# A change to a kernel

A Trainium2 kernel in raw Bass. Each change is traced through the code before it is run; then its result is given, and at the end why.

## The inputs

From the reference program:

~~~python
kernel_name = 'mk_metaformer_d2_conv_nhwc768_r4_8c67d3'
~~~

The reference program's inputs, by name, type and shape:

~~~text
x: float32 [1, 16, 16, 192]
L0_conv_w_qkv: float32 [192, 576]
L0_conv_b_qkv: float32 [576]
L0_conv_w_o: float32 [192, 192]
L0_conv_b_o: float32 [192]
L0_conv_rel_pos_h: float32 [31, 16]
L0_conv_rel_pos_w: float32 [31, 16]
L0_ffn_router_W: float32 [8, 192]
L0_ffn_gate_W_0: float32 [432, 192]
L0_ffn_gate_W_1: float32 [528, 192]
L0_ffn_gate_W_2: float32 [624, 192]
L0_ffn_gate_W_3: float32 [752, 192]
L0_ffn_gate_W_4: float32 [896, 192]
L0_ffn_gate_W_5: float32 [1088, 192]
L0_ffn_gate_W_6: float32 [1312, 192]
L0_ffn_gate_W_7: float32 [1584, 192]
L0_ffn_up_W_0: float32 [432, 192]
L0_ffn_up_W_1: float32 [528, 192]
L0_ffn_up_W_2: float32 [624, 192]
L0_ffn_up_W_3: float32 [752, 192]
L0_ffn_up_W_4: float32 [896, 192]
L0_ffn_up_W_5: float32 [1088, 192]
L0_ffn_up_W_6: float32 [1312, 192]
L0_ffn_up_W_7: float32 [1584, 192]
L0_ffn_down_W_0: float32 [192, 432]
L0_ffn_down_W_1: float32 [192, 528]
L0_ffn_down_W_2: float32 [192, 624]
L0_ffn_down_W_3: float32 [192, 752]
L0_ffn_down_W_4: float32 [192, 896]
L0_ffn_down_W_5: float32 [192, 1088]
L0_ffn_down_W_6: float32 [192, 1312]
L0_ffn_down_W_7: float32 [192, 1584]
L1_conv_qkv_w: float32 [576, 192]
L1_conv_qkv_b: float32 [576]
L1_conv_proj_w: float32 [192, 192]
L1_conv_proj_b: float32 [192]
L1_ffn_gate_w: float32 [8, 192]
L1_ffn_gate_b: float32 [8]
L1_ffn_w1: float32 [8, 768, 192]
L1_ffn_b1: float32 [8, 768]
L1_ffn_w2: float32 [8, 192, 768]
L1_ffn_b2: float32 [8, 192]
~~~

## The kernel

This version passes the check below. Parts that the changes do not touch are left out, as marked.

~~~python
from contextlib import ExitStack
import concourse.bass as bass
import numpy as np
from concourse import mybir
P = 128
F32 = mybir.dt.float32
F32R = mybir.dt.float32r
BF16 = mybir.dt.bfloat16
ALU = mybir.AluOpType
ACT = mybir.ActivationFunctionType
AX_X = mybir.AxisListType.X
TOK = 256
TT = TOK // P
GRID = 16
C = 192
CL = C - P
CH = C // 2
HEADS = 12
HD = C // HEADS
SLOT = 32
HB = P // SLOT
HG = HEADS // HB
QK = HG * P
SCALE = float(HD) ** -0.5
SLOTS = 96
PASSES = -(-TOK // SLOTS)
JOBS = 2 * TOK // SLOTS
RING = 4
DEPTH = 4
LAG = (2, 1)
TRING = 6
WEIGH_AFTER = (5, 9)
REL = 2 * GRID - 1
REL_W = GRID - 1 + P
E = 8
HID0 = [432, 528, 624, 752, 896, 1088, 1312, 1584]
HID1 = 4 * C
BANK = 512
# ... lines 39 to 41 left out
TILES1 = HID1 // P
SIZE1 = HID1 + HID1 // 2 + TILES1 * C
W_Q, W_K, W_V, W_OUT, W_ROUTER = 0, QK, 2 * QK, 2 * QK + C, 2 * QK + 2 * C
W_END = W_ROUTER + E
B_V, B_O, B_GATE = 0, C, 2 * C
B_END = B_GATE + E
C_QK = 3 * P + 4 + E
CONST_W = C_QK + 2 * 2 * HG
SCRATCH = HG * TOK * 3 + (HB + TRING - 3) * TT * TOK
KEEP_START, KEEP_SCORES, KEEP_ROUTE, KEEP_PLACE, KEEP_NORM = 12, (10, 7), 15, 3, 16
LN_EPS = [1e-6, 1e-5, 1e-6, 1e-5]
def metaformer_kernel(nc, x_in, weights, params, rel_in, const_in, experts0, experts1,
                      bias1_in, bias2_in, out):
    with ExitStack() as ctx:
        def sb(name, shape, dtype=F32):
            return ctx.enter_context(nc.sbuf_tensor(name, [P] + shape, dtype))
        def sem(name):
            return ctx.enter_context(nc.semaphore(name))
        w0 = sb("w0", [OFF0[E]])
        att = sb("att", [2, W_END])
        par = sb("par", [2, B_END])
        rel_t = sb("rel_t", [2, REL_W])
        const = sb("const", [CONST_W])
        ident, upper = const[:, 0:P], const[:, P:2 * P]
# ... lines 66 to 83 left out
        q_round, q_parts, k_hi, k_lo, rel_hi, rel_lo = (parts[:, i] for i in range(6))
        scratch = sb("scratch", [SCRATCH])
        used = [0]
        def carve(n):
            used[0] += n
            return scratch[:, used[0] - n:used[0]]
        qT = carve(HG * TOK).rearrange("p (g t) -> p g t", g=HG)
        v1 = sb("v1", [TT, HEADS, SLOT])
# ... lines 92 to 97 left out
        kT, relT = (probsT_room[:, (i + TRING - 4) * HG * TOK:(i + TRING - 3) * HG * TOK].rearrange("p (g t) -> p g t", g=HG)
                    for i in range(2))
# ... lines 100 to 114 left out
        def carve_w0(*shape):
            n = int(np.prod(shape))
            used_w0[0] += n
            names = "abc"[:len(shape)]
            return w0[:, used_w0[0] - n:used_w0[0]].rearrange(f"p ({' '.join(names)}) -> p {' '.join(names)}", **dict(zip(names, shape)))
        JOB_ROOMS = 2
# ... lines 121 to 138 left out
        job_regs = ctx.enter_context(nc.sbuf_tensor("job_regs", [1, 1 + JOBS], mybir.dt.int32))
# ... lines 140 to 142 left out
        counts = ctx.enter_context(nc.sbuf_tensor("counts", [1, E + 1], mybir.dt.int32))
# ... lines 144 to 148 left out
        ranked = sb("ranked", [TT, E])
        mask = sb("mask", [TT, E], BF16)
        router_sum = sb("router_sum", [E])
        red = sb("red", [6, TT])
        neg_top, total, top, rank_top = (red[:, i] for i in range(4))
        tmp = sb("tmp", [TT, E])
        combT = oT[:, 0, :]
        bank = [ctx.enter_context(nc.psum_tensor(f"bank{i}", [P, BANK], F32)) for i in range(8)]
        x_landed, const_landed, par_landed, rel_landed = (sem(s) for s in ("x_landed", "const_landed", "par_landed", "rel_landed"))
        att_landed = [sem(f"att_landed{i}") for i in range(2)]
        rest_landed = sem("rest_landed")
        e0_landed = [sem(f"e0_landed{i}") for i in range(E)]
        e1_landed = [sem(f"e1_landed{i}") for i in range(E)]
        bias_landed = sem("bias_landed")
        ones_set, zeros_set = sem("ones_set"), sem("zeros_set")
        vec_step = sem("vec_step")
        stats_ready, rstd_ready, xn_ready = sem("stats_ready"), sem("rstd_ready"), sem("xn_ready")
        xnT_psum, xnT_act, xnT_vec = sem("xnT_psum"), sem("xnT_act"), sem("xnT_vec")
        q_psum, k_psum, v_psum, rel_psum = sem("q_psum"), sem("k_psum"), sem("v_psum"), sem("rel_psum")
        q_ready, q_rounded, q_split = sem("q_ready"), sem("q_rounded"), sem("q_split")
        k_ready, k_rounded, k_split, v_ready = sem("k_ready"), sem("k_rounded"), sem("k_split"), sem("v_ready")
        rel_half, rel_ready, rel_rounded, rel_split = sem("rel_half"), sem("rel_ready"), sem("rel_rounded"), sem("rel_split")
        scores_psum, max_ready, probs_ready = sem("scores_psum"), sem("max_ready"), sem("probs_ready")
        probsT_psum, probsT_vec, probsT_act = sem("probsT_psum"), sem("probsT_vec"), sem("probsT_act")
# ... lines 173 to 187 left out
        def stream_sems(name):
            return {s: sem(f"{s}_{name}") for s in
                    ("up_psum", "silu_ready", "hidden_vec", "hidden_act", "hidden_used", "y_ready", "combined")}
# ... lines 191 to 205 left out
        def hidden_by_act(layer, n):
            return layer == 1 and n % 2 == 1
        def hidden_counts(layer, n):
            act = n // 2 if layer == 1 else 0
            return n - act, act
        def wait_hidden(eng, layer, sems, n):
            vec, act = hidden_counts(layer, n + 1)
            if hidden_by_act(layer, n):
                eng.wait_ge(sems["hidden_act"], act)
            else:
                eng.wait_ge(sems["hidden_vec"], vec)
        def up_bank(n):
            return bank[n % DEPTH][:, 0:2 * SLOTS].rearrange("p (u s) -> p u s", u=2)
        PAIR_AT = ((0, 0), (0, 1), (1, 0), (2, 0))
        OVER_CHOSEN = 1 + 2 * TT
        OVER_X = 4
        def weightedT_bank(pair):
            return bank[(7, 6, 7, 7)[pair]]
        def y_bank(e):
            return bank[5 + e % 2]
        PICK_JOB_AT, GATHER_JOB_AT, COPY_JOB_AT = (4, 1), (5, 2), (6, 0)
        def xn_count(n):
            return TT * (n + 1 + (n + 1) // 2)
        def largest_count(eng):
            eng.wait_ge(counts_ready, 1)
            return eng.value_load(counts[0:1, E:E + 1], min_val=0, max_val=TOK)
        def extra_passes(eng, most, body, skipped, i=1):
            for e in range(E):
                n = eng.value_load(counts[0:1, e:e + 1], min_val=0, max_val=TOK)
                with eng.If(n > i * SLOTS):
                    body(i, e)
                with eng.Else():
                    for s, k in skipped(i, e):
                        if k:
                            eng.drain().then_inc(s, k)
            if i + 1 < PASSES:
                with eng.If(most > (i + 1) * SLOTS):
                    extra_passes(eng, most, body, skipped, i + 1)
# ... lines 244 to 246 left out
            def rest(k):
                if k == JOBS:
                    otherwise(k)
                    return
                with eng.If(number > k):
                    body(k)
                    rest(k + 1)
                with eng.Else():
                    otherwise(k)
            rest(0)
        def tokens_of(e):
            return (xe_hi[:, e], xe_lo[:, e]) if e < E else (job_xe_hi[:, e - E], job_xe_lo[:, e - E])
        def bias1_of(e, u, t):
            at = u * STEPS1 + t
            return bias1[:, e * TILES1 + at:e * TILES1 + at + 1] if e < E else job_bias[:, e - E, at:at + 1]
        def steps_of(layer, e):
            return range(first_step[layer][e], first_step[layer][e + 1])
        def turned_by_act(n):
            return n % 3 == 2
        def wait_probsT(eng, n):
            if turned_by_act(n):
                eng.wait_ge(probsT_act, (n + 1) // 3)
            else:
                eng.wait_ge(probsT_vec, n + 1 - (n + 1) // 3)
        block = ctx.enter_context(nc.Block())
        @block.sync
        def _(sp):
            sp.dma_start(x[:], x_in.rearrange("(t p) c -> p t c", p=P)).then_inc(x_landed, 16)
            sp.dma_start(const[:], const_in[:, 0:CONST_W]).then_inc(const_landed, 16)
            sp.dma_start(att[0:CH, :, 0:W_V], weights[0][:, :, 0:W_V]).then_inc(att_landed[0], 16)
            sp.dma_start(att[0:CH, :, W_V:W_END], weights[0][:, :, W_V:W_END]).then_inc(rest_landed, 16)
            sp.dma_start(par[:], params).then_inc(par_landed, 16)
            sp.dma_start(rel_t[:], rel_in).then_inc(rel_landed, 16)
            sp.dma_start(onehot[:], const_in[:, CONST_W:CONST_W + TOK]).then_inc(rel_landed, 16)
            sp.dma_start(bias1[:], bias1_in).then_inc(bias_landed, 16)
            sp.dma_start(bias2[0:E, :], bias2_in).then_inc(bias_landed, 16)
            for e in range(E):
                sp.dma_start(w0[:, OFF0[e]:OFF0[e + 1]], experts0[:, OFF0[e]:OFF0[e + 1]]).then_inc(e0_landed[e], 16)
            sp.wait_ge(logit_psum, 1)
            sp.dma_start(att[0:CH], weights[1]).then_inc(att_landed[1], 16)
            sp.wait_ge(q_psum, 2)
            for e in range(E):
                sp.dma_start(w0[:, e * SIZE1:(e + 1) * SIZE1], experts1[:, e]).then_inc(e1_landed[e], 16)
            def load_job(k):
                expert = sp.value_load(job_regs[0:1, 1 + k:2 + k], min_val=0, max_val=E - 1)
                if k >= JOB_ROOMS:
                    sp.wait_ge(main[1]["hidden_used"], first_step[1][E + k - JOB_ROOMS + 1])
                at = job_weights_at[k % JOB_ROOMS]
                sp.dma_start(w0[:, at:at + SIZE1], experts1[:, bass.ds(expert, 1), :].rearrange("p e c -> p (e c)")).then_inc(job_landed[k], 16)
            jobs(sp, load_job, lambda k: None)
            sp.wait_ge(x_ready, 4)
            sp.dma_start(out.rearrange("(t p) c -> p t c", p=P), x[:]).then_inc(out_landed, 16)
            sp.wait_ge(out_landed, 16)
        @block.gpsimd
        def _(pool):
            nc.gpsimd.memset(v1[:, :, :, HD:HD + 1], 1.0).then_inc(ones_set, 1)
            nc.gpsimd.memset(v1[:, :, :, HD + 1:SLOT], 0.0).then_inc(ones_set, 1)
            nc.gpsimd.memset(ones[:], 1.0).then_inc(ones_set, 1)
            pool.wait_ge(ones_set, 3)
            nc.gpsimd.memset(xe_lo[CL:P, :, 0, :], 0.0).then_inc(zeros_set, 1)
            pool.wait_ge(zeros_set, 1)
            nc.gpsimd.memset(xe_lo[0:CL, :, 1, :], 0.0).then_inc(zeros_set, 1)
            pool.wait_ge(zeros_set, 2)
            pool.wait_ge(const_landed, 16)
            for n in range(4):
                pool.wait_ge(stats_ready, n + 1)
                nc.gpsimd.tensor_tensor(rstd[:], var_eps[:], small[:, 0:1].to_broadcast([P, TT]), ALU.pow).then_inc(rstd_ready, 1)
                if n == 2:
                    pool.wait_ge(stats_redone, 1)
                    nc.gpsimd.tensor_tensor(rstd[:], var_eps[:], small[:, 0:1].to_broadcast([P, TT]), ALU.pow).then_inc(rstd_redone, 1)
                if n == 0:
                    pool.wait_ge(rel_landed, 32)
                    nc.gpsimd.tensor_copy(onehot_r[:], onehot[:]).then_inc(ones_set, 1)
                    nc.gpsimd.tensor_copy(ones_b[:], ones[:]).then_inc(ones_set, 1)
                    nc.gpsimd.tensor_copy(upper_b[:], upper).then_inc(ones_set, 1)
                if n % 2 == 0:
                    layer = n // 2
                    for g in range(HG):
                        pool.wait_ge(k_ready, HG * layer + g + 1)
                        pool.wait_ge(k_rounded, HG * layer + g + 1)
                        nc.gpsimd.tensor_tensor(k_lo[:, g], kT[:, g], k_hi[:, g].bitcast(F32), ALU.subtract).then_inc(k_split, 1)
                    if layer == 0:
                        for g in range(HG):
                            pool.wait_ge(rel_ready, 2 * (g + 1))
                            pool.wait_ge(rel_rounded, g + 1)
                            nc.gpsimd.tensor_tensor(rel_lo[:, g], relT[:, g], rel_hi[:, g].bitcast(F32), ALU.subtract).then_inc(rel_split, 1)
                else:
                    layer = n // 2
                    pool.wait_ge(xn_ready, xn_count(n))
                    pool.wait_ge(xn_rounded, layer + 1)
                    nc.gpsimd.tensor_tensor(xn_lo, xn[:], xn_hi.bitcast(F32), ALU.subtract).then_inc(xn_split, 1)
                    if layer == 0:
                        pool.wait_ge(xn_split, 1)
                        pool.wait_ge(xnT_psum, 2)
                        nc.gpsimd.tensor_tensor(acc, x[:], xn[:, :, 0:C], ALU.add).then_inc(acc_ready, 1)
                    pool.wait_ge(place_ready, layer + 1)
                    pool.wait_ge(gate_ready, layer + 1)
                    pool.wait_ge(probsT_psum, (layer + 1) * HEADS)
                    if layer == 1:
                        pool.wait_ge(xn_split, 2)
                        nc.gpsimd.memset(job_xe_lo, 0.0).then_inc(zeros_job, 1)
                        pool.wait_ge(zeros_job, 1)
                    for e in range(E):
                        for t in range(TT):
                            nc.gpsimd.tensor_scalar(weighted[:, t, e, :], places, place[:, t, e:e + 1], gate[:, t, e:e + 1],
                                                    ALU.is_equal, ALU.mult).then_inc(weighted_ready, 1)
        @block.scalar
        def _(act):
            def norm_T(n):
                act.wait_ge(xnT_psum, n + 1)
                nc.scalar.copy(xnT[0:CH, 0, :], bank[6][0:CH, 0:TOK]).then_inc(xnT_act, 1)
                if n == 2:
                    nc.scalar.copy(xnT[0:CH, 1, :], bank[7][0:CH, 0:TOK]).then_inc(xnT_vec, 1)
            def load_table(func):
                nc.scalar.activation(table_of[0:1, :], ones[0:1, 0:1], func)
            def copy_o(layer, g):
                act.wait_ge(o_psum, layer * HEADS + (g + 1) * HB)
                act.wait_ge(q_split, HG * (layer + 1))
                nc.scalar.copy(qT[:, g, :], bank[6 + g % 2][:, 0:TOK]).then_inc(o_copied, 1)
            def copy_weightedT(layer, pair):
                act.wait_ge(weightedT_psum, 4 * layer + pair + 1)
                nc.scalar.copy(weightedT[0:SLOTS, 2 * pair:2 * pair + 2].rearrange("p e t -> p (e t)"),
                               weightedT_bank(pair)[0:SLOTS, :]).then_inc(weightedT_act, 1)
            def stream(layer, sems, ns, main_layer=None):
                for n in ns:
# ... lines 372 to 377 left out
                    elif hidden_by_act(layer, n):
# ... lines 379 to 383 left out
                        ins.then_inc(sems["hidden_act"], 1)
                    if main_layer is not None and (e, t) in PAIR_AT[1::2]:
                        copy_weightedT(layer, PAIR_AT.index((e, t)))
            act.wait_ge(ones_set, 3)
            load_table(ACT.Exp)
            for layer in range(2):
                norm_T(2 * layer)
                act.wait_ge(const_landed, 16)
                act.wait_ge(q_psum, layer + 1)
                order = [(g, which) for which in range(2) for g in range(HG)] if layer == 0 else [(g, which) for g in range(HG) for which in range(2)]
                for g, which in order:
                    part, done = ((qT, q_ready), (q_round, q_rounded))[which]
                    nc.scalar.activation(part[:, g, :], bank[2 + g // 2][:, (g % 2) * TOK:(g % 2 + 1) * TOK], ACT.Identity,
                                         bias=bias_qk[:, layer, g:g + 1]).then_inc(done, 1)
                if layer == 0:
                    act.wait_ge(rel_psum, 1)
                    for half in range(2):
                        rows = relT[:].rearrange("p g (r c) -> p r g c", c=GRID)[:, 8 * half:8 * half + 8]
                        nc.scalar.activation(rows, bank[5 + half][:, 0:HG * P].rearrange("p (r g c) -> p r g c", r=8, g=HG),
                                             ACT.Copy, scale=small[:, 1:2]).then_inc(rel_half, 1)
                for h in range(HEADS + 2):
                    if h < HEADS:
                        head = layer * HEADS + h
                        act.wait_ge(max_ready, head + 1)
                        if head >= HB:
                            act.wait_ge(probsT_psum, head - HB + 1)
                        if h == 0 and layer == 0:
                            act.wait_ge(ones_set, 4)
                        if h == 0 and layer == 1:
                            act.wait_ge(moe_done, TT)
                        for t in range(TT):
# ... lines 415 to 428 left out
                act.wait_ge(oT_psum, 2 * layer + 1)
                nc.scalar.copy(oT[0:CH, 0, :], bank[7][0:CH, 0:TOK]).then_inc(oT_ready, 1)
                act.wait_ge(oT_psum, 2 * layer + 2)
                nc.scalar.copy(oT[0:CH, 1, :], bank[2][0:CH, 0:TOK]).then_inc(oT_ready, 1)
                norm_T(2 * layer + 1)
                for t in range(TT):
# ... lines 435 to 456 left out
        def _(dve):
            steps = [0]
            def step(ins):
                steps[0] += 1
                ins.then_inc(vec_step, 1)
                dve.wait_ge(vec_step, steps[0])
            def tick(ins):
                steps[0] += 1
                ins.then_inc(vec_step, 1)
                return steps[0]
            def norm(n):
# ... lines 468 to 477 left out
                dve.wait_ge(vec_step, done[TT - 1])
                nc.vector.tensor_scalar(var_eps[:], mean_var[:, :, 1], LN_EPS[n], None, ALU.add).then_inc(stats_ready, 1)
                if n % 2 == 1:
                    dve.wait_ge(xnT_psum, n + 1)
                    nc.vector.tensor_copy(xnT[0:CH, 1, :], bank[7][0:CH, 0:TOK]).then_inc(xnT_vec, 1)
                dve.wait_ge(rstd_ready, n + 1)
                for t in range(TT):
# ... lines 485 to 489 left out
                if n == 0:
                    dve.wait_ge(xnT_psum, n + 1)
                    nc.vector.tensor_copy(xnT[0:CH, 1, :], bank[7][0:CH, 0:TOK]).then_inc(xnT_vec, 1)
            def redo_norm():
                for t in range(TT):
                    nc.vector.tensor_tensor(x[:, t, :], acc[:, t], bank[4][:, t * C:(t + 1) * C], ALU.add).then_inc(redo_step, 1)
                for t in range(TT):
                    dve.wait_ge(redo_step, t + 1)
# ... lines 498 to 501 left out
                dve.wait_ge(redo_step, 3 * TT)
                nc.vector.tensor_scalar(var_eps[:], mean_var[:, :, 1], LN_EPS[2], None, ALU.add).then_inc(stats_redone, 1)
                dve.wait_ge(rstd_redone, 1)
                for t in range(TT):
                    nc.vector.tensor_scalar(xn[:, t, 0:C], x[:, t, :], mean_var[:, t, 0:1], rstd[:, t:t + 1],
                                            ALU.subtract, ALU.mult).then_inc(xn_redone, 1)
            def attend(layer):
                dve.wait_ge(k_psum, layer + 1)
                if layer == 1:
                    dve.wait_ge(scores_psum, HEADS)
                for g in range(HG):
                    for part, done in ((k_hi, k_rounded), (kT, k_ready)):
                        nc.vector.tensor_scalar(part[:, g, :], bank[g // 2][:, (g % 2) * TOK:(g % 2 + 1) * TOK],
                                                bias_qk[:, layer, HG + g:HG + g + 1], SCALE,
                                                ALU.add, ALU.mult).then_inc(done, 1)
                for g in range(HG):
                    dve.wait_ge(q_ready, HG * layer + g + 1)
                    dve.wait_ge(q_rounded, HG * layer + g + 1)
                    nc.vector.scalar_tensor_tensor(q_parts[:, g], q_round[:, g].bitcast(F32), small[:, 3:4], qT[:, g],
                                                   ALU.mult, ALU.add).then_inc(q_split, 1)
                    if g == 0:
                        dve.wait_ge(v_psum, layer + 1)
                        dve.wait_ge(par_landed, 16)
                        for t in range(TT):
                            nc.vector.tensor_tensor(v1[:, t, :, 0:HD], bank[4][:, t * C:(t + 1) * C].rearrange("p (h d) -> p h d", d=HD),
                                                    par[:, layer, B_V:B_V + C].rearrange("p (h d) -> p h d", d=HD), ALU.add).then_inc(v_ready, 1)
                if layer == 0:
                    dve.wait_ge(rel_psum, 2)
                    dve.wait_ge(rel_half, 2)
                    for g in range(HG):
                        for half, b in enumerate((7, 3)):
                            cols = relT[:, g, :].rearrange("p (r c) -> p c r", c=GRID)[:, 8 * half:8 * half + 8]
                            new = bank[b][:, 0:HG * P].rearrange("p (c g r) -> p c g r", c=8, g=HG)[:, :, g]
                            nc.vector.scalar_tensor_tensor(cols, new, small[:, 2:3], cols, ALU.mult, ALU.add).then_inc(rel_ready, 1)
                        dve.wait_ge(rel_ready, 2 * (g + 1))
                        nc.vector.tensor_copy(rel_hi[:, g], relT[:, g]).then_inc(rel_rounded, 1)
                for h in range(HEADS + 2):
                    if h < HEADS:
                        dve.wait_ge(scores_psum, layer * HEADS + h + 1)
                        nc.vector.tensor_reduce(neg_max[:, h, :], bank[h % HB][:].rearrange("p (t k) -> p t k", t=TT),
                                                AX_X, ALU.max, negate=True).then_inc(max_ready, 1)
                    if h >= 2 and not turned_by_act(layer * HEADS + h - 2):
                        head = layer * HEADS + h - 2
                        dve.wait_ge(probsT_psum, head + 1)
                        if head % TRING >= TRING - 3:
# ... lines 547 to 551 left out
                def normalise(part, heads):
                    dve.wait_ge(o_turned, 2 * layer + part + 1)
                    n = heads.stop - heads.start
                    for t in range(TT):
                        o = bank[t][:, 0:QK].rearrange("p (h d) -> p h d", d=SLOT)[:, heads]
                        step(nc.vector.reciprocal(o_sum[:, t, heads], o[:, :, HD]))
                        nc.vector.tensor_tensor(o_tok[:, t, HD * heads.start:HD * heads.stop].rearrange("p (h d) -> p h d", d=HD), o[:, :, 0:HD],
                                                o_sum[:, t, heads].unsqueeze(2).to_broadcast([P, n, HD]), ALU.mult).then_inc(o_ready, 1)
                normalise(0, slice(0, 2 * HB))
                dve.wait_ge(router_sum_psum, layer + 1)
# ... lines 562 to 566 left out
                for t in range(TT):
                    nc.vector.tensor_tensor(x[:, t, :], x[:, t, :], bank[4][:, t * C:(t + 1) * C], ALU.add).then_inc(x_added, 1)
            def round_xn(layer):
                dve.wait_ge(xn_ready, xn_count(2 * layer + 1))
                dve.wait_ge(scores_psum, (layer + 1) * HEADS)
                nc.vector.tensor_copy(xn_hi, xn[:]).then_inc(xn_rounded, 1)
            def route(layer):
                dve.wait_ge(logit_psum, layer + 1)
                done = [steps[0]] * TT
                def both(make):
                    for t in range(TT):
                        dve.wait_ge(vec_step, done[t])
                        done[t] = tick(make(t))
# ... lines 580 to 598 left out
                for t in range(TT):
                    dve.wait_ge(vec_step, done[t])
                    nc.vector.scalar_tensor_tensor(mask[:, t], ranked[:, t], rank_top[:, t:t + 1], picks[:, t], ALU.is_equal, ALU.add).then_inc(picked, 1)
                dve.wait_ge(picked, TT * (layer + 1))
                last = nc.vector.tensor_tensor(gate[:], gate[:], mask[:], ALU.mult)
# ... lines 604 to 610 left out
                nc.vector.scalar_tensor_tensor(place[:], bank[4][:, 0:TT * E].rearrange("p (t e) -> p t e", e=E), 1.0, mask[:],
                                               ALU.add, ALU.mult).then_inc(place_ready, 1)
                dve.wait_ge(place_ready, layer + 1)
            def copy_weightedT(layer, pair):
                dve.wait_ge(weightedT_psum, 4 * layer + pair + 1)
                nc.vector.tensor_copy(weightedT[0:SLOTS, 2 * pair:2 * pair + 2].rearrange("p e t -> p (e t)"),
                                      weightedT_bank(pair)[0:SLOTS, :]).then_inc(weightedT_vec, 1)
            def copy_y(sems, e):
                if e >= 2:
                    dve.wait_ge(sems["combined"], e - 1)
                nc.vector.tensor_copy(y_out[0:SLOTS, e % 2, :], y_bank(e)[0:SLOTS, 0:C]).then_inc(sems["y_ready"], 1)
            def stream(layer, sems, ns, end):
                for n in ns:
                    e, t, m = steps_of_layer[layer][n]
                    if not hidden_by_act(layer, n):
                        dve.wait_ge(sems["silu_ready"] if layer == 0 else sems["up_psum"], n + 1)
                        if n >= RING:
                            dve.wait_ge(sems["hidden_used"], n - RING + 1)
# ... lines 629 to 653 left out
            def list_jobs():
                for i in range(PASSES - 1):
                    step(nc.vector.scalar_tensor_tensor(keys[:, i], count[:], float((i + 1) * SLOTS), places[:, i * E:(i + 1) * E],
                                                        ALU.is_gt, ALU.mult))
                every = keys.rearrange("p a b -> p (a b)")
                for k in range(JOBS):
                    step(nc.vector.tensor_reduce(job_key[:, k:k + 1], every, AX_X, ALU.max))
                    step(nc.vector.scalar_tensor_tensor(every, every, job_key[:, k:k + 1], every, ALU.not_equal, ALU.mult))
            def number_jobs():
                step(nc.vector.tensor_scalar(job_base, job_key, float(E), None, ALU.is_gt))
                step(nc.vector.scalar_tensor_tensor(job_expert, job_base, -float(E), job_key, ALU.mult, ALU.add))
                step(nc.vector.tensor_scalar(job_base, job_base, 1.0, float(SLOTS), ALU.add, ALU.mult))
                step(nc.vector.tensor_tensor(job_is, places[:, 0:E].unsqueeze(1).to_broadcast([P, JOBS, E]),
                                             job_expert.unsqueeze(2).to_broadcast([P, JOBS, E]), ALU.is_equal))
                step(nc.vector.tensor_scalar(job_number[:, 1:1 + JOBS], job_key, 0.0, None, ALU.is_gt))
                step(nc.vector.tensor_reduce(job_number[:, 0:1], job_number[:, 1:1 + JOBS], AX_X, ALU.add))
                step(nc.vector.tensor_scalar(job_number[:, 1:1 + JOBS], job_expert, -1.0, 0.0, ALU.add, ALU.max))
                nc.vector.tensor_copy(job_regs[:], job_number[0:1, :]).then_inc(jobs_ready, 1)
            def place_jobs():
                for values, result in ((place, job_place), (gate, job_gate)):
                    product = job_tmp[:, 0:TT * JOBS * E].rearrange("p (t j e) -> p t j e", t=TT, j=JOBS)
                    step(nc.vector.tensor_tensor(product, job_is.unsqueeze(1).to_broadcast([P, TT, JOBS, E]),
                                                 values[:].unsqueeze(2).to_broadcast([P, TT, JOBS, E]), ALU.mult))
                    step(nc.vector.tensor_reduce(result, product, AX_X, ALU.add))
                step(nc.vector.tensor_tensor(job_place, job_place, job_base.unsqueeze(1).to_broadcast([P, TT, JOBS]), ALU.subtract))
                product = job_tmp.rearrange("p (j t e) -> p j t e", j=JOBS, t=TILES1)
                step(nc.vector.tensor_tensor(product, job_is.unsqueeze(2).to_broadcast([P, JOBS, TILES1, E]),
                                             bias1[:].rearrange("p (e t) -> p t e", e=E).unsqueeze(1).to_broadcast([P, JOBS, TILES1, E]), ALU.mult))
                step(nc.vector.tensor_reduce(job_bias, product, AX_X, ALU.add))
            def pick_job(k):
                for t in range(TT):
                    nc.vector.tensor_scalar(job_chosen[:, k, t], places, job_place[:, t, k:k + 1], None, ALU.is_equal).then_inc(job_picked, 1)
                    nc.vector.tensor_scalar(job_weighted[:, k, t], places, job_place[:, t, k:k + 1], job_gate[:, t, k:k + 1],
                                            ALU.is_equal, ALU.mult).then_inc(job_picked, 1)
            def copy_tokens(done, tokens, new_hi, new_lo):
                hi, lo = tokens
                nc.vector.tensor_copy(hi, new_hi).then_inc(done, 1)
                for half in range(2):
                    rows = slice(CL * half, CL * (half + 1))
                    nc.vector.tensor_copy(lo[rows, half], new_lo[rows]).then_inc(done, 1)
            def copy_job(k):
                dve.wait_ge(job_gathered, k + 1)
                if k == 0:
                    dve.wait_ge(zeros_job, 1)
                copy_tokens(job_x, tokens_of(E + k), bank[7][:, 0:SLOTS], bank[7][:, SLOTS:2 * SLOTS])
                nc.vector.tensor_copy(job_weightedT[0:SLOTS, k, :], bank[7][0:SLOTS, TOK:2 * TOK]).then_inc(job_x, 1)
            def extra(i, e):
                done = over_chosen[i]
                nc.vector.tensor_scalar(over_place[:], place[:, :, e], -float(i * SLOTS), None, ALU.add).then_inc(done, 1)
                dve.wait_ge(done, OVER_CHOSEN * e + 1)
                for t in range(TT):
# ... lines 705 to 712 left out
            def skipped(i, e):
                return [(over_chosen[i], OVER_CHOSEN), (over_x[i], OVER_X), (over[i]["hidden_vec"], len(steps_of(0, e))),
                        (over[i]["y_ready"], 1)]
            def experts(layer):
                dve.wait_ge(scores_psum, (layer + 1) * HEADS)
                for batch in range(2):
                    some = slice(4 * batch, 4 * batch + 4)
                    for t in range(TT):
                        nc.vector.tensor_tensor(chosen[:, t, some], places.unsqueeze(1).to_broadcast([P, 4, SLOTS]),
                                                place[:, t, some].unsqueeze(2).to_broadcast([P, 4, SLOTS]), ALU.is_equal).then_inc(chosen_ready, 1)
                step(nc.vector.tensor_copy(count[:], bank[4][:, TT * E:(TT + 1) * E]))
                step(nc.vector.tensor_copy(counts[0:1, 0:E], count[0:1, :]))
# ... lines 725 to 738 left out
                if layer == 0:
                    dve.wait_ge(main[0]["combined"], E)
                    dve.wait_ge(acc_ready, 1)
                    for t in range(TT):
                        nc.vector.tensor_tensor(x[:, t, :], acc[:, t], bank[4][:, t * C:(t + 1) * C], ALU.add).then_inc(moe_done, 1)
                    norm(2)
                    with dve.If(most > SLOTS):
# ... lines 746 to 750 left out
                    def job(k):
                        if k > 0:
                            pick_job(k)
                            copy_job(k)
                        stream(1, main[1], steps_of(1, E + k), "job")
# ... lines 756 to 769 left out
            for t in range(TT):
                nc.vector.tensor_tensor(x[:, t, :], x[:, t, :], bank[4][:, t * C:(t + 1) * C], ALU.add).then_inc(x_ready, 2)
        @block.tensor
        def _(pe):
            def keep_clock(n, b=3):
                pe.wait_ge(ones_set, 3)
                for _ in range(n):
                    nc.tensor.matmul(bank[b][:, 0:P], ones[:], ones[:], start=True, stop=True)
            def norm_T(n):
# ... lines 779 to 793 left out
                pe.wait_ge(xnT_vec, n + 1)
            def project(out_ap, at):
                for half in range(2):
                    last = nc.tensor.matmul(out_ap, att[0:CH, half, at:at + P], xnT[0:CH, half, :], start=half == 0, stop=half == 1)
                return last
            def project_tokens(out_ap, t, cols):
                for half in range(2):
                    last = nc.tensor.matmul(out_ap, xnT[0:CH, half, t * P:(t + 1) * P], att[0:CH, half, cols],
                                            start=half == 0, stop=half == 1)
                return last
# ... lines 804 to 827 left out
            def turn(layer, h):
                head = layer * HEADS + h
                pe.wait_ge(probs_ready, TT * (head + 1))
                if head >= 2:
                    wait_probsT(pe, head - 2)
                for k in range(TT):
                    for t in range(TT):
                        at = k * TOK + t * P
                        last = nc.tensor.transpose(bank[4 + head % 2][:, at:at + P], probs[:, h % HB, t, k * P:(k + 1) * P], ident)
                last.then_inc(probsT_psum, 1)
            def weigh(layer, g):
# ... lines 839 to 842 left out
                    pe.wait_ge(o_copied, HG * layer + g - 1)
                for k in range(TT):
                    for b, head in enumerate(heads):
                        ins = nc.tensor.matmul(bank[6 + g % 2][SLOT * b:SLOT * (b + 1), 0:TOK], v1[:, k, g * HB + b, :],
                                               probsT[:, head % TRING, k, :], start=k == 0, stop=k == TT - 1,
                                               tile_position=(0, SLOT * b))
                        if k == TT - 1:
                            ins.then_inc(o_psum, 1)
            def attend(layer):
                pe.wait_ge(att_landed[layer], 16)
                for g in range(HG):
                    last = project(bank[g // 2][:, (g % 2) * TOK:(g % 2 + 1) * TOK],
                                   W_K + g * P)
                last.then_inc(k_psum, 1)
                for g in range(HG):
                    last = project(bank[2 + g // 2][:, (g % 2) * TOK:(g % 2 + 1) * TOK], W_Q + g * P)
                last.then_inc(q_psum, 1)
                if layer == 0:
                    pe.wait_ge(rest_landed, 16)
                for t in range(TT):
                    last = project_tokens(bank[4][:, t * C:(t + 1) * C], t, slice(W_V, W_V + C))
                last.then_inc(v_psum, 1)
                if layer == 0:
                    pe.wait_ge(rel_landed, 32)
                    pe.wait_ge(q_ready, HG)
                    for axis, banks in enumerate(((5, 6), (7, 3))):
                        order = "p g (r c) -> p r g c" if axis == 0 else "p g (r c) -> p c g r"
                        lines = qT[:].rearrange(order, c=GRID)
                        for i in range(GRID):
                            if (axis, i) == (1, GRID // 2):
                                pe.wait_ge(q_rounded, HG)
                            window = rel_t[:, axis, GRID - 1 - i:GRID - 1 - i + P]
                            at = (i % 8) * HG * GRID
                            last = nc.tensor.matmul(bank[banks[i // 8]][:, at:at + HG * GRID], window, lines[:, i],
                                                    start=True, stop=True)
                        last.then_inc(rel_psum, 1)
                pe.wait_ge(k_ready, HG * (layer + 1))
                pe.wait_ge(ones_set, 4)
                keep_clock(KEEP_SCORES[layer], 1)
                scores(layer, 0)
                pe.wait_ge(q_ready, HG * (layer + 1))
                pe.wait_ge(q_rounded, HG * (layer + 1))
                if layer == 0:
                    pe.wait_ge(rel_ready, 2 * HG)
                scores(layer, 1)
                pe.wait_ge(v_ready, TT * (layer + 1))
                for h in range(HEADS):
                    if h % 2 == 0 and 0 < h and h + 2 < HEADS:
                        scores(layer, h // 2 + 1)
                    turn(layer, h)
# ... lines 893 to 925 left out
            def router(layer):
                for t in range(TT):
                    last = project_tokens(bank[5][:, t * E:(t + 1) * E], t, slice(W_ROUTER, W_ROUTER + E))
                last.then_inc(logit_psum, 1)
                keep_clock(KEEP_ROUTE)
            def places_of(layer):
                pe.wait_ge(picked, TT * (layer + 1))
                pe.wait_ge(ones_set, 6)
                both = mask[:].rearrange("p t e -> p (t e)")
                nc.tensor.matmul(bank[4][:, 0:TT * E], upper_b[:], both, start=True, stop=False, skip_group_check=True)
                nc.tensor.matmul(bank[4][:, E:2 * E], ones_b[:], mask[:, 0], start=False, stop=True, skip_group_check=True)
                for t in range(TT):
                    last = nc.tensor.matmul(bank[4][:, 2 * E:3 * E], ones_b[:], mask[:, t], start=False, stop=t == TT - 1,
                                            skip_group_check=True)
                last.then_inc(place_psum, 1)
                keep_clock(KEEP_PLACE)
            def gather(out_ap, c, tokens, ready=None):
                for i, part in enumerate((xn_hi, xn_lo)):
                    for t in range(TT):
                        if ready is not None and i == 0:
                            pe.wait_ge(chosen_ready, ready + t + 1)
                        last = nc.tensor.matmul(out_ap, part[:, t, c * P:(c + 1) * P], tokens(t),
                                                start=i == 0 and t == 0, stop=i == 1 and t == TT - 1)
                return last
# ... lines 950 to 963 left out
            def down(layer, sems, n, begin):
                e, t, m = steps_of_layer[layer][n]
                if t == 0 and e >= 2:
                    pe.wait_ge(sems["y_ready"], e - 1)
                wait_hidden(pe, layer, sems, n)
                for u in range(layer + 1):
                    at = 3 * HID0[e] + t * C if layer == 0 else HID1 + HID1 // 2 + (t + u * STEPS1) * C
                    ins = nc.tensor.matmul(y_bank(e)[0:SLOTS, 0:C], hidden[0:m, n % RING, u], w0[0:m, begin + at:begin + at + C],
                                           start=t == 0 and u == 0, stop=n + 1 == first_step[layer][e + 1] and u == layer)
                ins.then_inc(sems["hidden_used"], 1)
            def combine(layer, sems, e, turned, first, last):
                pe.wait_ge(sems["y_ready"], e + 1)
                for t in range(TT):
                    ins = nc.tensor.matmul(bank[4][:, t * C:(t + 1) * C], turned[0:SLOTS, t * P:(t + 1) * P], y_out[0:SLOTS, e % 2, :],
                                           start=first and t == 0, stop=last, skip_group_check=True)
                ins.then_inc(sems["combined"], 1)
            def turn_weighted(layer, pair):
                for e in (2 * pair, 2 * pair + 1):
                    pe.wait_ge(weighted_ready, TT * (E * layer + e + 1))
                    for t in range(TT):
                        at = (e % 2) * TOK + t * P
                        last = nc.tensor.transpose(weightedT_bank(pair)[0:SLOTS, at:at + P], weighted[:, t, e, :], ident)
                last.then_inc(weightedT_psum, 1)
            def experts(layer):
# ... lines 988 to 1001 left out
                for n in main_steps[layer]:
# ... lines 1003 to 1007 left out
                    if n == 0 or n == 2:
                        pe.wait_ge(xe_act, 2 * layer + (1 if n == 0 else 2))
                        pe.wait_ge(xe_vec, 4 * layer + (2 if n == 0 else 4))
                    if n >= DEPTH:
                        wait_hidden(pe, layer, sems, n - DEPTH)
# ... lines 1013 to 1071 left out
            def skipped(i, e):
                k = len(steps_of(0, e))
                return [(over_gathered[i], 1), (over[i]["up_psum"], k), (over[i]["hidden_used"], k), (over[i]["combined"], 1)]
            def gather_job(k):
                pe.wait_ge(job_picked, 2 * TT * (k + 1))
                if k == 0:
                    pe.wait_ge(weightedT_act, 4)
                for c in range(2):
                    gather(bank[7][:, c * SLOTS:(c + 1) * SLOTS], c, lambda t: job_chosen[:, k, t])
                for t in range(TT):
                    last = nc.tensor.transpose(bank[7][0:SLOTS, TOK + t * P:TOK + (t + 1) * P], job_weighted[:, k, t], ident)
                last.then_inc(job_gathered, 1)
            def combine_last(e):
                combine(1, main[1], e, weightedT[:, e] if e < E else job_weightedT[:, e - E], False, True)
# ... lines 1086 to 1100 left out
            def second_layer():
                norm_T(2)
                attend(1)
                norm_T(3)
                router(1)
                places_of(1)
                experts(1)
# ... lines 1108 to 1117 left out
    def heads_apart(w):
        w = w.reshape(w.shape[0], HEADS, 1, HD)
        return np.concatenate([w, w], axis=2).reshape(w.shape[0], QK)
    def layer_weights(qkv, w_out, router):
        q, k, v = qkv[:, 0:C], qkv[:, C:2 * C], qkv[:, 2 * C:3 * C]
        both = np.concatenate([heads_apart(q), heads_apart(k), v, w_out, router], axis=1)
        return both.reshape(2, CH, W_END).transpose(1, 0, 2)
    def layer_params(b_qkv, b_out, b_gate):
        rows = np.concatenate([b_qkv[2 * C:3 * C], b_out, b_gate])
        return np.broadcast_to(rows, (P, rows.size))
    def apart_bias(b_qkv):
        return heads_apart(b_qkv[None, 0:2 * C].reshape(2, C)).reshape(2 * HG, P).T
# ... lines 1130 to 1165 left out
def kernel(**inputs):
    import concourse.bacc as bacc
    from concourse.bass_utils import run_bass_kernel_spmd
    nc = bacc.Bacc("TRN2", target_bir_lowering=False, num_devices=1)
    arrays = lay_out(inputs)
    args = [nc.dram_tensor(f"{name}_dram", a.shape, F32, kind="ExternalInput").ap() for name, a in arrays.items()]
    out = nc.dram_tensor("out_dram", (TOK, C), F32, kind="ExternalOutput").ap()
    metaformer_kernel(nc, *args, out)
    result = run_bass_kernel_spmd(nc, [{f"{name}_dram": a for name, a in arrays.items()}], core_ids=[0])
    return result.results[0]["out_dram"].reshape(1, GRID, GRID, C)
~~~

## The check

Each version is built for the chip and then run in the instruction-level simulator with its race detector on. The run must end, and the outputs must be finite and agree with the reference within bounds. A version can fail by a data race, a semaphore race, a deadlock, NaN or inf, wrong values, a read of memory that it has not written, or a refusal by the build. The simulator fills memory that was never written with NaN and refuses most reads of bytes that still belong to an earlier tile.

## Change 1, to the kernel above

~~~diff
--- before.py
+++ after.py
@@ -48,7 +48,7 @@
 C_QK = 3 * P + 4 + E
 CONST_W = C_QK + 2 * 2 * HG
 SCRATCH = HG * TOK * 3 + (HB + TRING - 3) * TT * TOK
-KEEP_START, KEEP_SCORES, KEEP_ROUTE, KEEP_PLACE, KEEP_NORM = 12, (10, 7), 15, 3, 16
+KEEP_START, KEEP_SCORES, KEEP_ROUTE, KEEP_PLACE, KEEP_NORM = 12, (0, 7), 15, 3, 16
 LN_EPS = [1e-6, 1e-5, 1e-6, 1e-5]
 def metaformer_kernel(nc, x_in, weights, params, rel_in, const_in, experts0, experts1,
                       bias1_in, bias2_in, out):
@@ -155,8 +155,7 @@
         combT = oT[:, 0, :]
         bank = [ctx.enter_context(nc.psum_tensor(f"bank{i}", [P, BANK], F32)) for i in range(8)]
         x_landed, const_landed, par_landed, rel_landed = (sem(s) for s in ("x_landed", "const_landed", "par_landed", "rel_landed"))
-        att_landed = [sem(f"att_landed{i}") for i in range(2)]
-        rest_landed = sem("rest_landed")
+        k_landed, q_landed, rest_landed, att_landed = (sem(s) for s in ("k_landed", "q_landed", "rest_landed", "att_landed"))
         e0_landed = [sem(f"e0_landed{i}") for i in range(E)]
         e1_landed = [sem(f"e1_landed{i}") for i in range(E)]
         bias_landed = sem("bias_landed")
@@ -273,17 +272,18 @@
         def _(sp):
             sp.dma_start(x[:], x_in.rearrange("(t p) c -> p t c", p=P)).then_inc(x_landed, 16)
             sp.dma_start(const[:], const_in[:, 0:CONST_W]).then_inc(const_landed, 16)
-            sp.dma_start(att[0:CH, :, 0:W_V], weights[0][:, :, 0:W_V]).then_inc(att_landed[0], 16)
+            sp.dma_start(att[0:CH, :, W_Q:W_K], weights[0][:, :, W_Q:W_K]).then_inc(q_landed, 16)
+            sp.dma_start(att[0:CH, :, W_K:W_V], weights[0][:, :, W_K:W_V]).then_inc(k_landed, 16)
+            sp.dma_start(rel_t[:], rel_in).then_inc(rel_landed, 16)
             sp.dma_start(att[0:CH, :, W_V:W_END], weights[0][:, :, W_V:W_END]).then_inc(rest_landed, 16)
             sp.dma_start(par[:], params).then_inc(par_landed, 16)
-            sp.dma_start(rel_t[:], rel_in).then_inc(rel_landed, 16)
             sp.dma_start(onehot[:], const_in[:, CONST_W:CONST_W + TOK]).then_inc(rel_landed, 16)
             sp.dma_start(bias1[:], bias1_in).then_inc(bias_landed, 16)
             sp.dma_start(bias2[0:E, :], bias2_in).then_inc(bias_landed, 16)
             for e in range(E):
                 sp.dma_start(w0[:, OFF0[e]:OFF0[e + 1]], experts0[:, OFF0[e]:OFF0[e + 1]]).then_inc(e0_landed[e], 16)
             sp.wait_ge(logit_psum, 1)
-            sp.dma_start(att[0:CH], weights[1]).then_inc(att_landed[1], 16)
+            sp.dma_start(att[0:CH], weights[1]).then_inc(att_landed, 16)
             sp.wait_ge(q_psum, 2)
             for e in range(E):
                 sp.dma_start(w0[:, e * SIZE1:(e + 1) * SIZE1], experts1[:, e]).then_inc(e1_landed[e], 16)
@@ -327,7 +327,7 @@
                         nc.gpsimd.tensor_tensor(k_lo[:, g], kT[:, g], k_hi[:, g].bitcast(F32), ALU.subtract).then_inc(k_split, 1)
                     if layer == 0:
                         for g in range(HG):
-                            pool.wait_ge(rel_ready, 2 * (g + 1))
+                            pool.wait_ge(rel_ready, HG + g + 1)
                             pool.wait_ge(rel_rounded, g + 1)
                             nc.gpsimd.tensor_tensor(rel_lo[:, g], relT[:, g], rel_hi[:, g].bitcast(F32), ALU.subtract).then_inc(rel_split, 1)
                 else:
@@ -396,8 +396,8 @@
                     nc.scalar.activation(part[:, g, :], bank[2 + g // 2][:, (g % 2) * TOK:(g % 2 + 1) * TOK], ACT.Identity,
                                          bias=bias_qk[:, layer, g:g + 1]).then_inc(done, 1)
                 if layer == 0:
-                    act.wait_ge(rel_psum, 1)
                     for half in range(2):
+                        act.wait_ge(rel_psum, half + 1)
                         rows = relT[:].rearrange("p g (r c) -> p r g c", c=GRID)[:, 8 * half:8 * half + 8]
                         nc.scalar.activation(rows, bank[5 + half][:, 0:HG * P].rearrange("p (r g c) -> p r g c", r=8, g=HG),
                                              ACT.Copy, scale=small[:, 1:2]).then_inc(rel_half, 1)
@@ -514,27 +514,31 @@
                         nc.vector.tensor_scalar(part[:, g, :], bank[g // 2][:, (g % 2) * TOK:(g % 2 + 1) * TOK],
                                                 bias_qk[:, layer, HG + g:HG + g + 1], SCALE,
                                                 ALU.add, ALU.mult).then_inc(done, 1)
+                def add_v():
+                    dve.wait_ge(v_psum, layer + 1)
+                    dve.wait_ge(par_landed, 16)
+                    for t in range(TT):
+                        nc.vector.tensor_tensor(v1[:, t, :, 0:HD], bank[4][:, t * C:(t + 1) * C].rearrange("p (h d) -> p h d", d=HD),
+                                                par[:, layer, B_V:B_V + C].rearrange("p (h d) -> p h d", d=HD), ALU.add).then_inc(v_ready, 1)
                 for g in range(HG):
                     dve.wait_ge(q_ready, HG * layer + g + 1)
                     dve.wait_ge(q_rounded, HG * layer + g + 1)
                     nc.vector.scalar_tensor_tensor(q_parts[:, g], q_round[:, g].bitcast(F32), small[:, 3:4], qT[:, g],
                                                    ALU.mult, ALU.add).then_inc(q_split, 1)
-                    if g == 0:
-                        dve.wait_ge(v_psum, layer + 1)
-                        dve.wait_ge(par_landed, 16)
-                        for t in range(TT):
-                            nc.vector.tensor_tensor(v1[:, t, :, 0:HD], bank[4][:, t * C:(t + 1) * C].rearrange("p (h d) -> p h d", d=HD),
-                                                    par[:, layer, B_V:B_V + C].rearrange("p (h d) -> p h d", d=HD), ALU.add).then_inc(v_ready, 1)
-                if layer == 0:
-                    dve.wait_ge(rel_psum, 2)
+                    if g == 0 and layer == 1:
+                        add_v()
+                if layer == 0:
                     dve.wait_ge(rel_half, 2)
-                    for g in range(HG):
-                        for half, b in enumerate((7, 3)):
+                    for half, b in enumerate((7, 3)):
+                        dve.wait_ge(rel_psum, 3 + half)
+                        for g in range(HG):
                             cols = relT[:, g, :].rearrange("p (r c) -> p c r", c=GRID)[:, 8 * half:8 * half + 8]
                             new = bank[b][:, 0:HG * P].rearrange("p (c g r) -> p c g r", c=8, g=HG)[:, :, g]
                             nc.vector.scalar_tensor_tensor(cols, new, small[:, 2:3], cols, ALU.mult, ALU.add).then_inc(rel_ready, 1)
-                        dve.wait_ge(rel_ready, 2 * (g + 1))
-                        nc.vector.tensor_copy(rel_hi[:, g], relT[:, g]).then_inc(rel_rounded, 1)
+                            if half == 1:
+                                dve.wait_ge(rel_ready, HG + g + 1)
+                                nc.vector.tensor_copy(rel_hi[:, g], relT[:, g]).then_inc(rel_rounded, 1)
+                    add_v()
                 for h in range(HEADS + 2):
                     if h < HEADS:
                         dve.wait_ge(scores_psum, layer * HEADS + h + 1)
@@ -849,20 +853,21 @@
                         if k == TT - 1:
                             ins.then_inc(o_psum, 1)
             def attend(layer):
-                pe.wait_ge(att_landed[layer], 16)
-                for g in range(HG):
-                    last = project(bank[g // 2][:, (g % 2) * TOK:(g % 2 + 1) * TOK],
-                                   W_K + g * P)
-                last.then_inc(k_psum, 1)
-                for g in range(HG):
-                    last = project(bank[2 + g // 2][:, (g % 2) * TOK:(g % 2 + 1) * TOK], W_Q + g * P)
-                last.then_inc(q_psum, 1)
-                if layer == 0:
-                    pe.wait_ge(rest_landed, 16)
-                for t in range(TT):
-                    last = project_tokens(bank[4][:, t * C:(t + 1) * C], t, slice(W_V, W_V + C))
-                last.then_inc(v_psum, 1)
-                if layer == 0:
+                if layer == 1:
+                    pe.wait_ge(att_landed, 16)
+                def project_k():
+                    for g in range(HG):
+                        last = project(bank[g // 2][:, (g % 2) * TOK:(g % 2 + 1) * TOK], W_K + g * P)
+                    last.then_inc(k_psum, 1)
+                def project_q():
+                    for g in range(HG):
+                        last = project(bank[2 + g // 2][:, (g % 2) * TOK:(g % 2 + 1) * TOK], W_Q + g * P)
+                    last.then_inc(q_psum, 1)
+                if layer == 0:
+                    pe.wait_ge(q_landed, 16)
+                    project_q()
+                    pe.wait_ge(k_landed, 16)
+                    project_k()
                     pe.wait_ge(rel_landed, 32)
                     pe.wait_ge(q_ready, HG)
                     for axis, banks in enumerate(((5, 6), (7, 3))):
@@ -873,9 +878,18 @@
                                 pe.wait_ge(q_rounded, HG)
                             window = rel_t[:, axis, GRID - 1 - i:GRID - 1 - i + P]
                             at = (i % 8) * HG * GRID
-                            last = nc.tensor.matmul(bank[banks[i // 8]][:, at:at + HG * GRID], window, lines[:, i],
+                            wide = 1 if i + 1 == GRID else 2
+                            last = nc.tensor.matmul(bank[banks[i // 8]][:, at:at + wide * HG * GRID], window, lines[:, i:i + wide],
                                                     start=True, stop=True)
-                        last.then_inc(rel_psum, 1)
+                            if i % 8 == 7:
+                                last.then_inc(rel_psum, 1)
+                    pe.wait_ge(rest_landed, 16)
+                else:
+                    project_k()
+                    project_q()
+                for t in range(TT):
+                    last = project_tokens(bank[4][:, t * C:(t + 1) * C], t, slice(W_V, W_V + C))
+                last.then_inc(v_psum, 1)
                 pe.wait_ge(k_ready, HG * (layer + 1))
                 pe.wait_ge(ones_set, 4)
                 keep_clock(KEEP_SCORES[layer], 1)
~~~

### Trace

1. The diff, in order.
- `KEEP_SCORES` becomes `(0, 7)`: ten layer-0 filler matmuls on bank 1 go.
- Semaphores: `att_landed` list becomes one; `k_landed`, `q_landed` are new. Net one more.
- `sp`: the load of `att` columns 0:W_V is split at W_K; the `rel_t` load moves earlier.
- `pool`: the `rel_lo` wait becomes `HG + g + 1`.
- `act`: waits `rel_psum` 1, then 2, for banks 5 and 6.
- `dve`: `add_v` runs after the rel block in layer 0; the rel loop runs half-outer; `rel_psum` 3 and 4 guard banks 7 and 3.
- `pe`: layer 0 projects q, k, rel, then v; rel matmuls become two lines wide; `rel_psum` is incremented four times.

2. Weights. W_Q=0, W_K=QK=3·128=384, W_V=768. The three layer-0 DMAs write 0:384, 384:768, 768:W_END, disjoint and complete. `project_q` reads W_Q+g·128..+128 for g=0,1,2, so 0:384, after `pe.wait_ge(q_landed, 16)`. `project_k` reads 384:768 after `k_landed`. v reads from 768 after `rest_landed`; the router comes later on the same queue. Each semaphore has one DMA and a wait for 16, which the Trainium skill on DMA gives as the only value that means all data landed. Layer 1 waits `att_landed` 16, and its DMA is issued only after `logit_psum` 1, which follows every layer-0 projection. Closed.

3. `rel_landed` has two DMAs in flight. Can a wait pass between them? Both printed waits ask for 32, the sum of both full increments, so neither passes before both landed, whatever the new order on the queue.

4. The wide matmul. HG·GRID=48. At axis 0, i=0: `at`=0, `wide`=2, output columns 0:96 of bank 5, moving operand lines 0 and 1 with the window of line 0. Columns 48:96 are thus wrong for line 1. At i=1: columns 48:144, `start=True`, so 48:96 is overwritten with line 1 under its own window. Does the overwrite come in order? The Trainium skill on TensorE says matmuls start and complete in program order, and the PSUM page says a first-in-group matmul overwrites the elements it names. At i=7: `at`=336, columns 336:432, within 512; line 8's wrong product falls in 384:432, and readers take `0:HG * P`=0:384 only. i=8 restarts at column 0 of bank 6 and writes line 8 properly. i=14 writes 288:384, i=15 has `wide`=1 and writes 336:384. Every column read is last written by its own line.

5. Does the wide form run past `lines`, or break an operand rule? At i=14 it takes lines 14:16; at i=15, 15:16. Shape is [128, 2, 3, 16]: partition plus three steps (16, 256, 1 for axis 0; 1, 256, 16 for axis 1). This fits the 4-D operand layout; the width is 96, under 512. All of `qT` is written before, by `pe.wait_ge(q_ready, HG)`. Output is a flat 96 against 2·3·16=96, in the same element order. Legal.

6. Could a widened matmul enter bank 3 too early, where `act` still reads q? Bank 3 is `banks[1]` of axis 1, entered only at i=8, behind `pe.wait_ge(q_rounded, HG)`. At axis 1, i=7 the extra columns are in bank 7. Since `act` in layer 0 issues all of `q_ready` and then all of `q_rounded`, the wait covers both reads of bank 3.

7. `rel_psum` values. Increments occur at i=7 and 15 of each axis: 1 after bank 5, 2 after bank 6, 3 after bank 7, 4 after bank 3. `act` half 0 waits 1, half 1 waits 2: banks 5, 6. `dve` half 0 waits 3 for bank 7, half 1 waits 4 for bank 3. After each count no rel matmul touches that bank again, so a reader does not meet a PE write there. Only `pe` increments it.

8. `rel_ready` values. Half 0: g=0,1,2 give 1,2,3. Half 1: 4,5,6. `rel_hi` for g=0 waits 4 (both halves of g=0 done), g=1 waits 5, g=2 waits 6. `pool` waits HG+g+1, the same values, plus `rel_rounded` g+1. The old value 2·(g+1) would have been too small, but it is changed in both places. The columns of the two halves are disjoint, and `relT` rows from `act` are ordered by `rel_half` 2. PE's `rel_ready` 2·HG=6 is still the total. `scores` is left out; its own waits cannot be checked. Before `scores(layer, 0)` no printed wait covers `rel_hi`, before or after the change, so the body presumably holds it; counts of `rel_rounded` and `rel_split` keep their meaning per g.

9. Deadlock. PE: q, k, waits `rel_landed` and `q_ready` 3 (act, needing `q_psum` 1, already issued), then `q_rounded` 3 (act, which needs nothing more from PE), rel, `rest_landed`, v. DVE: `k_psum`, `k_ready`, `q_split`, `rel_half` 2, `rel_psum` 3 and 4, then `v_psum` 1. PE reaches v without any DVE increment from this stretch. PE then waits `k_ready` 3 (done earlier by DVE), issues scores, and waits `v_ready` 2, given by `add_v` before DVE's first `scores_psum` wait. No cycle appears. In layer 1 the order is k, q, v with `add_v` at g=0, as before.

10. Bank reuse after the move. `turn(0, 0)` writes bank 4, read by `add_v`: `pe.wait_ge(v_ready, TT * (layer + 1))` closes it. `turn(0, 1)` writes bank 5, read by `act`: DVE's `rel_ready` follows `rel_half` 2, and PE waits `rel_ready` 6. Bank 3 for scores of head 3 is written in `scores(layer, 1)`, behind the same 6 and `q_rounded`. Banks 0 and 1 wait `k_ready` 3, whose kT pass comes after k_hi on DVE for every g.

11. Filler removal. `keep_clock(0, 1)` keeps only its wait; the products on bank 1 were read by nobody. `add_v` and the projectors use locals defined before the call, and `par_landed` goes along with `add_v`. One extra semaphore is small; the printed names give no sign of the limit.

12. Forecast: no fault follows from the printed lines. The riskiest access is the doubled rel output, whose wrong second half is rewritten by the next `start=True` matmul or lies past column 384, unread; the slice `[:, 0:HG * P]` closes that. What remains open is the left-out `scores`, should it wait on an intermediate `rel_ready`. The version is expected to pass.

Verdict before the run: it passes the check (chance of passing: 88 in 100).

### Result

The version passed the check. It also gave the right result on a Trainium2 chip.

## Why change 1 passed

A near version failed with a semaphore race:

~~~text
SemaphoreRace: PE (I-3206) waits for semaphore $104 att_landed0 >= 16, which can be met by SP (I-54) (incremented it to 16) and also by SP (I-55) (incremented it to 32): on hardware the wait may pass after either.
~~~

From that version to this one:

~~~diff
--- before.py
+++ after.py
@@ -156,6 +156,5 @@
         bank = [ctx.enter_context(nc.psum_tensor(f"bank{i}", [P, BANK], F32)) for i in range(8)]
         x_landed, const_landed, par_landed, rel_landed = (sem(s) for s in ("x_landed", "const_landed", "par_landed", "rel_landed"))
-        att_landed = [sem(f"att_landed{i}") for i in range(2)]
-        rest_landed = sem("rest_landed")
+        k_landed, q_landed, rest_landed, att_landed = (sem(s) for s in ("k_landed", "q_landed", "rest_landed", "att_landed"))
         e0_landed = [sem(f"e0_landed{i}") for i in range(E)]
         e1_landed = [sem(f"e1_landed{i}") for i in range(E)]
@@ -274,6 +273,6 @@
             sp.dma_start(x[:], x_in.rearrange("(t p) c -> p t c", p=P)).then_inc(x_landed, 16)
             sp.dma_start(const[:], const_in[:, 0:CONST_W]).then_inc(const_landed, 16)
-            for some in (slice(W_Q, W_K), slice(W_K, W_V)):
-                sp.dma_start(att[0:CH, :, some], weights[0][:, :, some]).then_inc(att_landed[0], 16)
+            sp.dma_start(att[0:CH, :, W_Q:W_K], weights[0][:, :, W_Q:W_K]).then_inc(q_landed, 16)
+            sp.dma_start(att[0:CH, :, W_K:W_V], weights[0][:, :, W_K:W_V]).then_inc(k_landed, 16)
             sp.dma_start(rel_t[:], rel_in).then_inc(rel_landed, 16)
             sp.dma_start(att[0:CH, :, W_V:W_END], weights[0][:, :, W_V:W_END]).then_inc(rest_landed, 16)
@@ -285,5 +284,5 @@
                 sp.dma_start(w0[:, OFF0[e]:OFF0[e + 1]], experts0[:, OFF0[e]:OFF0[e + 1]]).then_inc(e0_landed[e], 16)
             sp.wait_ge(logit_psum, 1)
-            sp.dma_start(att[0:CH], weights[1]).then_inc(att_landed[1], 16)
+            sp.dma_start(att[0:CH], weights[1]).then_inc(att_landed, 16)
             sp.wait_ge(q_psum, 2)
             for e in range(E):
@@ -855,5 +854,6 @@
                             ins.then_inc(o_psum, 1)
             def attend(layer):
-                pe.wait_ge(att_landed[layer], 16)
+                if layer == 1:
+                    pe.wait_ge(att_landed, 16)
                 def project_k():
                     for g in range(HG):
@@ -865,6 +865,7 @@
                     last.then_inc(q_psum, 1)
                 if layer == 0:
+                    pe.wait_ge(q_landed, 16)
                     project_q()
-                    pe.wait_ge(att_landed[0], 32)
+                    pe.wait_ge(k_landed, 16)
                     project_k()
                     pe.wait_ge(rel_landed, 32)
~~~

The split of the layer-0 weight load is where this could most easily have broken. Two DMAs now write `att` columns 0:384 and 384:768, and `pe` starts on the first part alone. In this version each has its own semaphore: `pe.wait_ge(q_landed, 16)` precedes `project_q()` and `pe.wait_ge(k_landed, 16)` precedes `project_k()`. Each wait asks for the full increment of its only DMA.

The near version incremented `att_landed[0]` by 16 from both DMAs in its `for some in (...)` loop, and `pe.wait_ge(att_landed[layer], 16)` stood before `project_q()`. The message names that wait: `att_landed0 >= 16` can be met by SP (I-54), which took it to 16, or by SP (I-55), which took it to 32. The value 16 therefore does not say which part landed. The later wait for 32 was the sum of both and is not what the message names.

The rule stands in the message, and the Trainium skill on DMA agrees: with two DMAs in flight on one semaphore, a wait for the first 16 can pass on increments from the second, so a transfer that is waited for alone while the other is in flight needs its own. That stale weights would reach `project_q()` on a chip in the near version is not run.

The trace in hindsight. The forecast was right. Step 2 decided it: one DMA and a wait for 16 for each of `q_landed`, `k_landed`, `rest_landed` and `att_landed`. Step 3 tested the shared semaphore whose DMAs the diff reorders, `rel_landed`; its printed waits ask for 32.

Step 8 is false in "The old value 2·(g+1) would have been too small": with the half-outer loop the needed values are 4, 5, 6 and the old ones 2, 4, 6, so only g=0 and g=1 fall short; g=2 is equal.

Step 8's "the body presumably holds it" and step 10's claim for bank 3 rested on the left-out `scores`. The pass settles the doubt in step 12 for the simulator, and the chip run gave the right result; neither prints the waits.

To carry over. When one load is split into several DMAs so that a consumer can start on the first part, check that each partial wait has a semaphore that no other part's DMA increments, unless that increment is ordered after the wait or after the increments that the wait counts; on a shared one without such an order only the sum of all the increments is a safe wait.
